# A change to a kernel

A Trainium2 kernel in raw Bass. Each change is traced through the code before it is run; then its result is given, and at the end why.

## The inputs

From the reference program:

~~~python
kernel_name = 'mk_early_fusion_embed_d1_tok_img1024_r4_a88a71'
~~~

The reference program's inputs, by name, type and shape:

~~~text
x: float32 [8, 64, 256, 4]
x_txt: int32 [8, 128]
L0_tok_Wq_w: float32 [64, 64]
L0_tok_Wq_b: float32 [64]
L0_tok_Wk_w: float32 [64, 64]
L0_tok_Wk_b: float32 [64]
L0_tok_Wv_w: float32 [64, 64]
L0_tok_Wv_b: float32 [64]
L0_tok_w_bias: float32 [256, 256]
L0_tok_out_w: float32 [256, 256]
L0_tok_out_b: float32 [256]
L0_tok_ln_g: float32 [256]
L0_tok_ln_b: float32 [256]
L0_tok_local_mask: bool [256, 256]
L0_txt_W_E: float32 [50257, 256]
L0_attn_Wq: float32 [256, 256]
L0_attn_bq: float32 [256]
L0_attn_Wk: float32 [256, 256]
L0_attn_bk: float32 [256]
L0_attn_Wv: float32 [256, 256]
L0_attn_bv: float32 [256]
L0_attn_Wo: float32 [256, 256]
L0_attn_bo: float32 [256]
L0_attn_emb_rel_k: float32 [1, 9, 16]
L0_attn_emb_rel_v: float32 [1, 9, 16]
L0_ffn_Wg: float32 [8, 256, 256]
L0_ffn_Wu: float32 [8, 256, 256]
L0_ffn_Wd: float32 [8, 256, 256]
L0_ffn_Wr: float32 [256, 8]
L0_ffn_temperature: float32 [1]
~~~

## The kernel

This version passes the check below. Parts that the changes do not touch are left out, as marked.

~~~python
from contextlib import ExitStack
import numpy as np
import concourse.bass as bass
from concourse import mybir
F32 = mybir.dt.float32
F32R = mybir.dt.float32r
BF16 = mybir.dt.bfloat16
I32 = mybir.dt.int32
U8 = mybir.dt.uint8
ALU = mybir.AluOpType
ACT = mybir.ActivationFunctionType
AX = mybir.AxisListType.X
P = 128
NB = 8
F, L, H = 64, 256, 4
E = H * F
KT = E // P
TXT = 128
T = L + TXT
TT = T // P
IT = L // P
AH, AD = 16, 16
WIN = 4
NJ = 2 * WIN + 1
NE = 8
# ... lines 26 to 28 left out
KST = SLOTS * AD
Q_PART = [0, 0, 1, 0, 2, 1]
K_PART = [0, 1, 0, 2, 0, 1]
BL = 32
WD_ = BL + 2 * WIN
ROW = WD_ * AH
BT = 64
WB = BT + 2 * WIN
ROWB = WB * AH
RJ = NJ * AH
# ... lines 39 to 43 left out
GRP = 4
PTS = 6
VC = AD + 1
EPS = 1e-5
ITEMS = AH * TT // 2
WINS = P // BL
# ... lines 50 to 61 stand in the diff
CENTER = float(np.float32(1.0 / np.e))
class Signal:
    def __init__(self, sem, n, unit=1, first=0):
        self.sem, self.n, self.unit, self.first = sem, n, unit, first
    def at(self, b, k):
        return b * (self.n * self.unit) + k * self.unit + self.first
def fusion_block(nc, a, out):
# ... lines 69 to 75 left out
    def sig(name, n, unit=1, first=0):
        return Signal(sem(name), n, unit, first)
    with ctx:
# ... lines 79 to 82 left out
        earlier = sb("earlier", [P, NE, NE])
# ... lines 84 to 87 left out
        out_w = sb("out_w", [P, KT, E])
        ln_g = sb("ln_g", [P, E])
        ln_b = sb("ln_b", [P, E])
        bv_all = sb("bv_all", [P, E])
        bo_all = sb("bo_all", [P, E])
        bq4 = sb("bq4", [P, KT])
        bk1 = sb("bk1", [P, KT])
        w_q = sb("w_q", [P, KT, E])
        w_k = sb("w_k", [P, KT, E])
        w_v = sb("w_v", [P, KT, E])
        w_o = sb("w_o", [P, KT, E])
        rel_k = sb("rel_k", [P, KT, NJ, AH])
        rel_v0 = sb("rel_v0", [P, AH, AD])
        rel_v1 = sb("rel_v1", [RJ - P, AH, AD])
        wg_hi = sb("wg_hi", [P, NE, KT, FI], F32R)
        wg_lo = sb("wg_lo", [P, NE, KT, FI], F32R)
        wu_hi = sb("wu_hi", [P, NE, KT, FI], F32R)
        wu_lo = sb("wu_lo", [P, NE, KT, FI], F32R)
        w_d = sb("w_d", [P, NE, FT, E])
        w_r = sb("w_r", [P, KT, NE])
        wr_hi = sb("wr_hi", [P, KT, NE], F32R)
        wr_lo = sb("wr_lo", [P, KT, NE], F32R)
# ... lines 110 to 112 left out
        txt_row = sb("txt_row", [P, E])
        hid = sb("hid", [P, TT, E])
# ... lines 115 to 121 left out
        o_sb = sb("o_sb", [P, AH // GRP, T])
        res = sb("res", [P, TT, E])
        x2_hi = sb("x2_hi", [P, KT, T], F32R)
        x2_lo = sb("x2_lo", [P, KT, T], F32R)
        wgt = sb("wgt", [P, TT, NE])
# ... lines 127 to 137 left out
        Z = sb("scratch", [P, ZF])
        def zone(start, *dims, rows=P):
            n = int(np.prod(dims))
            v = Z[0:rows, start:start + n]
            names = "abcd"[:len(dims)]
            if len(dims) > 1:
                v = v.rearrange(f"p ({' '.join(names)}) -> p {' '.join(names)}",
                                **{c: d for c, d in zip(names[1:], dims[1:])})
            return v
        p_t = zone(0, PTS, TT, TP)[:, :, :, PAD:PAD + T]
        ek, ekv = zone(0, IT, E), zone(512, IT, E)
        eq, dd, y_t = zone(1024, KT, L), zone(1536, KT, L), zone(2048, KT, L)
        xn = zone(4928, TT, E)
        xn_t = zone(5696, KT, T)
        qf, kf = zone(2304, KT, T), zone(3072, KT, T)
        rest = zone(4928, KT, T)
        rel_log = zone(3840, TT, RJ)
        parts = [Z[:, at:at + KT * T // 2].bitcast(BF16).rearrange("p (m t) -> p m t", m=KT)
                 for at in range(0, 6 * KT * T // 2, KT * T // 2)]
        rel_w = zone(0, TT, RJ)
        rwt0, rwt1 = zone(512, T), zone(896, T, rows=RJ - P)
        attn, attn_t = zone(1280, TT, E), zone(4800, KT, T)
        rden = zone(2048, TT, AH)
        xn2 = zone(5600, TT, E)
        rt = [zone(6400 + 32 * i, TT, NE) for i in range(9)]
        rsum = zone(6700, TT)
        rpair = zone(6720, TT, NE, NE)
        rpair2 = zone(6920, TT, NE, NE)
        emb_k_rows = zone(7640, NJ)
        emb_v_rows0, emb_v_rows1 = zone(7656, AD), zone(7672, AD)
        staged_w = [zone(n * NE // 2 * KT * FI, NE // 2, KT, FI) for n in range(2)]
        rel_log_b = Z[:, 4272:4272 + TT * RJ // 2].bitcast(BF16).rearrange("p (i r) -> p i r", i=TT)
        BAND_AT = ZF - TT * ROWB // 2
        band_t = Z[:, BAND_AT:ZF].bitcast(BF16).rearrange("p (i w h) -> p i w h", i=TT, h=AH)
# ... lines 172 to 177 stand in the diff
        d_band_s = nc.dram_tensor("d_band_s", [BAND], F32, kind="Internal").ap()
        d_band_w = nc.dram_tensor("d_band_w", [BAND], F32, kind="Internal").ap()
        def dram(t, offset, *dims):
            return bass.AP(tensor=t.tensor, offset=offset, ap=[list(d) for d in dims])
        loaded = [sem(f"loaded{g}") for g in range(3)]
# ... lines 183 to 214 left out
        win_done = sig("win_done", WINS * AH // 2)
        pv_done = sig("pv_done", AH // GRP)
        o_copied = sig("o_copied", AH // GRP)
        win_out = sig("win_out", 4, 16)
        relw_in = sig("relw_in", 3, 16)
# ... lines 220 to 227 stand in the diff
        res_ready = sig("res_ready", TT)
        ln3 = sig("ln3", 3 * TT)
        x2_pe, x2_hi_done, x2_lo_done = sig("x2_pe", 2), sig("x2_hi_done", 2), sig("x2_lo_done", 2)
        r_pe = sig("r_pe", 1)
        r_act = sig("r_act", 3)
        R_STEPS = 24
        r_dve = sig("r_dve", R_STEPS)
        gate_pe, up_pe = sig("gate_pe", NE * FT), sig("up_pe", NE * FT)
        silu_done = sig("silu_done", NE * FT)
        h_done = sig("h_done", NE * FT)
        down_pe = sig("down_pe", 2 * NE)
        acc_done = sig("acc_done", NE * TT, first=1)
        stored = sig("stored", 1, 16, first=16)
        units = [("gate", 0), ("up", 0), ("gate", 1), ("up", 1)]
        for e in range(NE):
            if e + 1 < NE:
                units += [("gate", 2 * e + 2), ("up", 2 * e + 2)]
            units += [("down", e, 0), ("down", e, 1)]
            if e + 1 < NE:
                units += [("gate", 2 * e + 3), ("up", 2 * e + 3)]
        after = {"up": "hidden", "down": "accumulate"}
# ... lines 249 to 251 left out
        def schedule(attention, ffn):
            left = list(units) if ffn else []
            steps = []
            late, owed = [], []
            seen = {"up": 0, "down": 0}
            def flush():
                while late:
                    steps.append(late.pop(0))
            def fill(n):
                for _ in range(min(n, len(left))):
# ... lines 262 to 268 stand in the diff
                        seen[unit[0]] += 1
# ... lines 270 to 276 stand in the diff
            for name, n in FILL_MIX:
                if name not in LATE_STEPS or ffn:
                    steps.append((name,))
                fill(n)
                if name == "mix_out" and not ffn:
                    steps.append(("prepare",))
            if not ffn:
                steps.append(("weights",))
            for n in range(ITEMS):
                steps.append(("maxima", n))
                fill(FILL_MAXIMA[n])
# ... lines 288 to 299 stand in the diff
                steps.append(("attend", n, dict(seen)))
                g, at = divmod(n - 7, 6)
                if g >= 0 and at < TT:
                    steps.append(("values", g, at, dict(seen)))
                if n >= 9 and (n - 9) % 6 == 0:
                    steps.append(("copy", (n - 9) // 6))
# ... lines 306 to 319 stand in the diff
                part = parts.get(step[0])
                if part is not None:
                    part(f if step[0] in LATE_STEPS else b, *step[1:])
            for s in schedule(True, False):
                do(s, 0, None)
# ... lines 325 to 329 left out
        def acc_of(parts):
            return TT * (parts // 2) + 2 * (parts % 2)
# ... lines 332 to 335 left out
        def _(sp):
            groups = [[
# ... lines 338 to 343 left out
                (wkv[F:F + 1, 0:F], a["L0_tok_Wk_b"].unsqueeze(0)),
                (wkv[F:F + 1, F:2 * F], a["L0_tok_Wv_b"].unsqueeze(0)),
                (wq_t[0:F, :], a["tok_wq_t"]), (wq_t[F:F + 1, :], a["L0_tok_Wq_b"].unsqueeze(0)),
# ... lines 347 to 366 left out
            for r in range(P // AD):
                groups[2].append((emb_k_rows[AD * r:AD * (r + 1)],
                                  a["L0_attn_emb_rel_k"].rearrange("o j d -> d (o j)")))
            for j in range(NJ):
                rows = slice(AH * j, AH * (j + 1)) if j < P // AH else slice(0, AH)
                at = emb_v_rows0 if j < P // AH else emb_v_rows1
                groups[2].append((at[rows], dram(emb_v, j * AD, (0, AH), (1, AD))))
            def load(g):
                assert len(groups[g]) == N_LOADS[g]
                with nc.allow_non_contiguous_dma(reason="small bias and embedding columns, once"):
                    for dst, src in groups[g]:
                        sp.dma_start(dst, src).then_inc(loaded[g], 16)
            load(0)
            def mix_in(b):
# ... lines 381 to 405 left out
            def project_rel(b):
# ... lines 407 to 412 left out
                def stack(st, base, order):
                    for n in range(SLOTS):
                        sp.dma_start(
                            st[AD * n:AD * (n + 1)],
                            d_parts[base + order[n]].rearrange("(h d) t -> d h t", d=AD)
# ... lines 418 to 423 left out
                for c in range(P // BT):
                    sp.dma_start(
                        dram(d_band_t, c * BT * ROWB, (ROWB + AH, BT), (P * ROWB, TT), (1, RJ)),
# ... lines 427 to 437 left out
                for i in range(TT):
                    sp.dma_start(
                        dram(d_band_s, LEAD + (i * P) * (ROW + AH) - WIN * ROW + WIN * AH,
                             (ROW + AH, P), (ROW, NJ), (1, AH)),
                        rel_log[:, i].rearrange("p (j h) -> p j h", j=NJ)).then_inc(rel_s_out.sem, 16)
# ... lines 443 to 452 left out
            def weights(b):
                sp.wait_ge(proj_pe.sem, proj_pe.at(b, 10))
                sp.wait_ge(consts, N_CONSTS)
                for n in range(4):
                    half = slice(n % 2 * NE // 2, (n % 2 + 1) * NE // 2)
# ... lines 458 to 461 left out
            def negate(b, half, seen):
                sp.wait_ge(neg_act.sem, neg_act.at(b, half + 1))
                sp.wait_ge(neg_dve.sem, neg_dve.at(b, half + 1))
                sp.dma_start(d_neg[half].rearrange("i h t -> h i t"), neg_max[:]
                             ).then_inc(neg_out.sem, 16)
# ... lines 467 to 473 stand in the diff
                        dram(d_band_w, LEAD + c * BPITCH, (ROW, BL), (P // BL * BPITCH, TT), (1, ROW)),
                        band_w[c * BL:(c + 1) * BL].rearrange("p i w h -> p i (w h)")
                    ).then_inc(win_out.sem, 16)
                sp.wait_ge(win_out.sem, win_out.at(b, 4))
                sp.wait_ge(pv_done.sem, pv_done.at(b, AH // GRP))
                for i in range(TT):
                    sp.dma_start(
                        rel_w[:, i].rearrange("p (j h) -> p j h", j=NJ),
                        dram(d_band_w, LEAD + (i * P) * (ROW + AH) - WIN * ROW + WIN * AH,
                             (ROW + AH, P), (ROW, NJ), (1, AH))).then_inc(relw_in.sem, 16)
            def store(f):
                sp.wait_ge(acc_done.sem, acc_done.at(f, NE * TT))
                sp.dma_start(out[f].rearrange("(i p) e -> p i e", p=P), res[:]).then_inc(stored.sem, 16)
            rounds(sp, {"mix_in": mix_in, "prepare": prepare, "project_rel": project_rel,
                        "weights": weights, "negate": negate, "turn_weights": windows_back,
# ... lines 489 to 491 left out
        def _(pe):
            def turn(dst, src, rows=P):
                return pe.transpose(dst, src, ident[0:rows, 0:rows])
            pe.wait_ge(loaded[0], 16 * N_LOADS[0])
            pe.wait_ge(ew_exp, 1)
            for si in range(IT):
                for ti in range(IT):
                    last = turn(S[:, si, ti * P:(ti + 1) * P],
                                Z[:, 1024 + ti * L + si * P:1024 + ti * L + (si + 1) * P])
                last.then_inc(ew_turned, 1)
            def mix_in(b):
# ... lines 503 to 515 left out
            def mix_sums(b):
# ... lines 517 to 519 left out
                for m in range(KT):
                    for i in range(IT):
                        mm = pe.matmul(O[:, m * L:(m + 1) * L], ek[:, i, m * P:(m + 1) * P],
# ... lines 523 to 530 left out
            def mix_out(b):
# ... lines 532 to 535 left out
                for i in range(IT):
                    for k in range(KT):
                        pe.matmul(S[:, 1, i * E:(i + 1) * E], y_t[:, k, i * P:(i + 1) * P], out_w[:, k, :],
                                  start=(k == 0), stop=False, skip_group_check=True)
                    for h in range(H):
                        mm = pe.matmul(S[:, 1, i * E + h * F:i * E + (h + 1) * F],
# ... lines 542 to 544 left out
            def turned(src, ready, steps, done, b, bank=0):
                pe.wait_ge(ready.sem, ready.at(b, steps))
                for k in range(KT):
                    for i in range(TT):
                        last = turn(S[:, bank + k, i * P:(i + 1) * P], src[:, i, k * P:(k + 1) * P])
                    last.then_inc(done.sem, 1)
            def turn_norm(b):
                turned(xn, ln2, 3 * TT, xt_pe, b)
            banks = [S[:, 2], S[:, 0], S[:, 1], O]
            def project_qk(b):
# ... lines 555 to 563 left out
            def project_rel(b):
                for i, copied in enumerate((2, 2, 4)):
                    pe.wait_ge(proj_act.sem, proj_act.at(b, copied))
                    for m in range(KT):
                        mm = pe.matmul(banks[i][:, 0:RJ], qf[:, m, i * P:(i + 1) * P],
# ... lines 569 to 571 left out
            def project_v(b):
                for i in range(TT):
                    pe.wait_ge(proj_act.sem, proj_act.at(b, 5 + i))
                    for k in range(KT):
                        mm = pe.matmul(banks[(3 + i) % 4][:, 0:E], xn_t[:, k, i * P:(i + 1) * P],
                                       w_v[:, k, :], start=(k == 0), stop=(k == KT - 1))
                    mm.then_inc(proj_pe.sem, 1)
            def maxima(b, n):
# ... lines 580 to 586 left out
                for l, (h, i) in enumerate(tiles_of(n)):
# ... lines 588 to 590 left out
                    for c in range(P // BT):
                        rows = slice(c * BT, (c + 1) * BT)
                        first, last = i * P + c * BT == 0, i * P + (c + 1) * BT == T
                        w0, w1 = (WIN if first else 0), (WB - WIN if last else WB)
# ... lines 595 to 603 left out
            def negate(b, half, seen):
                pe.wait_ge(max_done.sem, max_done.at(b, (half + 1) * ITEMS // 2))
                if seen["down"]:
                    pe.wait_ge(acc_done.sem, acc_done.at(b - 1, acc_of(seen["down"])))
                if half:
                    pe.wait_ge(neg_dve.sem, neg_dve.at(b, half))
                for i in range(TT):
                    last = turn(S[0:AH // 2, 5, i * P:(i + 1) * P],
                                maxima_sb[:, i, half * AH // 2:(half + 1) * AH // 2])
                last.then_inc(neg_pe.sem, 1)
            def negated(b, half):
                pe.wait_ge(neg_dve.sem, neg_dve.at(b, half + 1))
            def attend(b, n, seen):
# ... lines 617 to 621 left out
                if n == 2:
                    pe.wait_ge(neg_dve.sem, neg_dve.at(b, 2))
                    if seen["down"]:
                        pe.wait_ge(acc_done.sem, acc_done.at(b - 1, acc_of(seen["down"])))
                if n >= 3:
                    pe.wait_ge(exp_done.sem, exp_done.at(b, n - 2))
                for l, (h, i) in enumerate(tiles_of(n)):
# ... lines 629 to 631 left out
            def values(b, g, i, seen):
                if i == 0:
# ... lines 634 to 636 left out
                    elif seen["up"]:
                        pe.wait_ge(h_done.sem, h_done.at(b - 1, seen["up"]))
                for l in range(GRP):
                    h = GRP * g + l
                    mm = pe.matmul(S[32 * l:32 * l + VC, 6 + g % 2, 0:T], v_one[:, i, h, :],
                                   p_t[:, h % PTS, i, :], start=(i == 0), stop=(i == TT - 1),
# ... lines 643 to 677 stand in the diff
                for i in range(TT):
                    dst = D[:, i // 2, (i % 2) * E:(i % 2 + 1) * E]
                    for k in range(KT):
                        mm = pe.matmul(dst, attn_t[:, k, i * P:(i + 1) * P], w_o[:, k, :],
                                       start=(k == 0), stop=(k == KT - 1))
                    mm.then_inc(wo_pe.sem, 1)
            def turn_x2(b):
                turned(xn2, ln3, 3 * TT, x2_pe, b, 6)
            def router(b):
# ... lines 687 to 689 left out
                for i in range(TT):
                    n = 0
                    for xs, ws in ((x2_hi, wr_hi), (x2_hi, wr_lo), (x2_lo, wr_hi)):
                        for k in range(KT):
                            mm = pe.matmul(S[:, 5, i * NE:(i + 1) * NE], xs[:, k, i * P:(i + 1) * P],
# ... lines 695 to 697 left out
            def hidden_tile(f, n, dst, hi, lo, done, free):
# ... lines 699 to 702 left out
                for ws, xs in ((hi, x2_hi), (hi, x2_lo), (lo, x2_hi)):
                    for k in range(KT):
                        mm = pe.matmul(dst[:, 0:T], ws[:, e, k, m * P:(m + 1) * P], xs[:, k, :],
# ... lines 706 to 708 left out
            def gate(f, n):
                hidden_tile(f, n, G, wg_hi, wg_lo, gate_pe, silu_done)
            def up(f, n):
                hidden_tile(f, n, U, wu_hi, wu_lo, up_pe, h_done)
            def down(f, e, part):
# ... lines 714 to 717 left out
                if e:
                    pe.wait_ge(acc_done.sem, acc_done.at(f, acc_of(2 * e - 1 + part)))
                for i in ((0, 1), (2,))[part]:
                    for m in range(FT):
                        mm = pe.matmul(D[:, i // 2, (i % 2) * E:(i % 2 + 1) * E],
                                       hT[:, (FT * e + m) % 3, i * P:(i + 1) * P], w_d[:, e, m, :],
                                       start=(m == 0), stop=(m == FT - 1))
                mm.then_inc(down_pe.sem, 1)
            rounds(pe, {"mix_in": mix_in, "mix_sums": mix_sums, "mix_out": mix_out,
# ... lines 727 to 733 stand in the diff
        def _(act):
            act.wait_ge(wb_masked, 1)
            nc.scalar.activation(zone(1024, IT, L), zone(0, IT, L), ACT.Exp).then_inc(ew_exp, 1)
            act.wait_ge(ew_turned, IT)
            nc.scalar.activation(ew_t[:], S[:, 0:IT, 0:L], ACT.Copy).then_inc(ew_ready, 1)
            def mix_in(b):
# ... lines 740 to 747 left out
            def prepare(b):
                act.wait_ge(loaded[2], 16 * N_LOADS[2])
                nc.scalar.activation(bq4[:], bq4[:], ACT.Copy, scale=AD ** -0.5).then_inc(consts, 1)
                nc.scalar.activation(wr_hi[:], w_r[:], ACT.Copy).then_inc(wr_high, 1)
            def turn_norm(b):
                if not later(b):
                    act.wait_ge(consts, N_CONSTS)
                for k in range(KT):
                    act.wait_ge(xt_pe.sem, xt_pe.at(b, k + 1))
                    nc.scalar.activation(xn_t[:, k], S[:, k, 0:T], ACT.Copy).then_inc(xt_act.sem, 1)
            banks = [S[:, 2], S[:, 0], S[:, 1], O]
            def project_qk(b):
                for n in range(4):
                    act.wait_ge(proj_pe.sem, proj_pe.at(b, n + 1))
                    dst, bias, scale = (qf, bq4, AD ** -0.5) if n < 2 else (kf, bk1, 1.0)
                    nc.scalar.activation(dst[:, n % 2], banks[n][:, 0:T], ACT.Identity,
                                         bias=bias[:, n % 2:n % 2 + 1], scale=scale
                                         ).then_inc(proj_act.sem, 1)
                    if n == 1:
                        act.wait_ge(proj_act.sem, proj_act.at(b, 2))
                        nc.scalar.activation(parts[0], qf, ACT.Copy).then_inc(proj_act.sem, 1)
            def project_rel(b):
                for i in range(TT):
                    act.wait_ge(proj_pe.sem, proj_pe.at(b, 5 + i))
                    nc.scalar.activation(rel_log[:, i], banks[i][:, 0:RJ], ACT.Copy
                                         ).then_inc(proj_act.sem, 1)
                act.wait_ge(proj_act.sem, proj_act.at(b, 5))
                nc.scalar.activation(parts[3], kf, ACT.Copy).then_inc(proj_act.sem, 1)
                act.wait_ge(proj_act.sem, proj_act.at(b, 8))
                nc.scalar.activation(rel_log_b, rel_log, ACT.Copy).then_inc(proj_act.sem, 1)
            def weights(b):
                for n in range(4):
                    hi = (wg_hi, wu_hi)[n // 2]
                    act.wait_ge(gu_loaded[n], 16)
                    nc.scalar.activation(hi[:, n % 2 * NE // 2:(n % 2 + 1) * NE // 2], staged_w[n % 2],
                                         ACT.Copy).then_inc(gu_high, 1)
            def negate(b, half, seen):
# ... lines 785 to 789 left out
                nc.scalar.activation(neg_max[:, 0], S[0:AH // 2, 5, 0:T], ACT.Copy, scale=-1.0
                                     ).then_inc(neg_act.sem, 1)
            def attend(b, n, seen):
# ... lines 793 to 796 left out
                if h >= PTS and n % 3 == 0:
                    act.wait_ge(pv_done.sem, pv_done.at(b, (h - PTS) // GRP + 1))
                    act.wait_ge(win_done.sem, win_done.at(b, WINS * ((h - PTS) // 2 + 1)))
                s0 = h % PTS
                dst = p_t[:, s0:s0 + 2, i, :] if h2 > h else p_t[:, s0, 0:2, :]
                c0 = 2 * (n % 3)
                nc.scalar.activation(dst, S[:, c0:c0 + 2, PAD:PAD + T], ACT.Exp).then_inc(exp_done.sem, 1)
# ... lines 804 to 814 stand in the diff
                    nc.scalar.activation(attn_t[:, k], S[:, k, 0:T], ACT.Copy).then_inc(at_act.sem, 1)
            def turn_x2(b):
                for k in range(KT):
                    act.wait_ge(x2_pe.sem, x2_pe.at(b, k + 1))
                    nc.scalar.activation(x2_hi[:, k], S[:, 6 + k, 0:T], ACT.Copy).then_inc(x2_hi_done.sem, 1)
            def router(b):
                act.wait_ge(r_pe.sem, r_pe.at(b, 1))
                nc.scalar.activation(rt[0], S[:, 5, 0:TT * NE].rearrange("p (i e) -> p i e", i=TT),
                                     ACT.Exp, scale=neg_temp[:]).then_inc(r_act.sem, 1)
                act.wait_ge(r_dve.sem, r_dve.at(b, R_DIST))
                nc.scalar.activation(rt[4], rt[3], ACT.Exp, scale=-1.0 / 0.1).then_inc(r_act.sem, 1)
                nc.scalar.activation(rt[5], rt[3], ACT.Exp, scale=-1.0 / 0.3).then_inc(r_act.sem, 1)
            def gate(f, n):
# ... lines 828 to 831 left out
            rounds(act, {"mix_in": mix_in, "prepare": prepare, "turn_norm": turn_norm,
                         "project_qk": project_qk, "project_rel": project_rel, "weights": weights,
                         "negate": negate, "attend": attend, "copy": copy, "turn_weights": turn_weights,
                         "turn_attn": turn_attn, "turn_x2": turn_x2, "router": router, "gate": gate})
        @block.vector
        def _(dve):
# ... lines 838 to 840 left out
            dve.memset(spare[:, 3:4], 0.0).then_inc(acc_done.sem, 1)
            dve.wait_ge(loaded[0], 16 * N_LOADS[0])
            dve.tensor_copy(zone(1024, IT, L), Z[:, 512:640].bitcast(U8).rearrange("p (i s) -> p i s", i=IT)
                            ).then_inc(mask_float, 1)
            dve.wait_ge(mask_float, 1)
            dve.tensor_tensor(zone(0, IT, L), zone(0, IT, L), zone(1024, IT, L), ALU.mult
# ... lines 847 to 858 left out
            def norm(b, sg, rooted, src, dst, tiles):
                dve.wait_ge(rooted.sem, rooted.at(b, 2))
                for i in range(tiles):
                    dve.tensor_scalar(dst(i), src(i), mv[:, i, 0:1], rstd[:, i:i + 1], ALU.subtract,
                                      ALU.mult).then_inc(sg.sem, 1)
            def mix_in(b):
                for i in range(IT):
                    dve.wait_ge(mix_act.sem, mix_act.at(b, i + 1))
                    dve.tensor_tensor(ekv[:, i].rearrange("p (h d) -> p h d", h=H),
                                      ek[:, i].rearrange("p (h d) -> p h d", h=H),
                                      S[:, i].rearrange("p (h c) -> p h c", h=H)[:, :, F:2 * F],
                                      ALU.mult).then_inc(mix_dve.sem, 1)
            def mix_sums(b):
                dve.wait_ge(mix_act.sem, mix_act.at(b, 3))
                dve.wait_ge(mix_pe.sem, mix_pe.at(b, 4))
                dve.scalar_tensor_tensor(dd.rearrange("p m t -> p (m t)"), eq.rearrange("p m t -> p (m t)"),
                                         1.0, O[:, 0:KT * L], ALU.add, ALU.mult).then_inc(mix_dve.sem, 1)
                dve.wait_ge(mix_dve.sem, mix_dve.at(b, 3))
                dve.reciprocal(dd, dd).then_inc(mix_dve.sem, 1)
                dve.wait_ge(mix_pe.sem, mix_pe.at(b, 5))
                dve.wait_ge(mix_dve.sem, mix_dve.at(b, 4))
                dve.tensor_tensor(y_t.rearrange("p m t -> p (m t)"), S[:, 0, 0:KT * L],
                                  dd.rearrange("p m t -> p (m t)"), ALU.mult).then_inc(mix_dve.sem, 1)
            def mixed(i):
                return S[:, 1, i * E:(i + 1) * E]
            def mix_out(b):
                dve.wait_ge(mix_pe.sem, mix_pe.at(b, 7))
                stats(b, mix_dve, 5, mixed, IT)
            def mix_norm(b):
                norm(b, mix_dve, mix_root, mixed, lambda i: hid[:, i], IT)
            def prepare(b):
                dve.wait_ge(loaded[2], 16 * N_LOADS[2])
                for m in range(KT):
                    dve.tensor_tensor(rel_k[:, m], emb_k_rows.unsqueeze(2).broadcast_to([P, NJ, AH]),
                                      head_of_row[:, m].unsqueeze(1).broadcast_to([P, NJ, AH]), ALU.mult
                                      ).then_inc(consts, 1)
                for dst, rows, n in ((rel_v0, emb_v_rows0, P), (rel_v1, emb_v_rows1, RJ - P)):
                    dve.tensor_tensor(dst[:], rows[0:n].unsqueeze(1).broadcast_to([n, AH, AD]),
                                      head_of_rel[0:n].unsqueeze(2).broadcast_to([n, AH, AD]), ALU.mult
                                      ).then_inc(consts, 1)
                dve.reciprocal(neg_temp[:], neg_temp[:]).then_inc(temp_inverse, 1)
                dve.wait_ge(temp_inverse, 1)
                dve.tensor_scalar(neg_temp[:], neg_temp[:], -1.0, None, ALU.mult).then_inc(consts, 1)
# ... lines 902 to 905 left out
            def norm_stats(b):
                dve.wait_ge(hid_ready.sem, hid_ready.at(b, 5))
                stats(b, ln2, 0, lambda i: hid[:, i], TT)
            def turn_norm(b):
                norm(b, ln2, ln2_root, lambda i: hid[:, i], lambda i: xn[:, i], TT)
            banks = [O, S[:, 2], S[:, 0]]
            def project_rel(b):
                for n, (src, p3) in enumerate(((qf, parts[0:3]), (kf, parts[3:6]))):
# ... lines 914 to 922 left out
            def project_v(b):
                for i in range(TT):
                    dve.wait_ge(proj_pe.sem, proj_pe.at(b, 8 + i))
                    dve.tensor_tensor(v_one[:, i, :, 0:AD],
                                      banks[i][:, 0:E].rearrange("p (h d) -> p h d", h=AH),
                                      bv_all[:].rearrange("p (h d) -> p h d", h=AH), ALU.add
                                      ).then_inc(v_done.sem, 1)
            def maxima(b, n):
                dve.wait_ge(max_pe.sem, max_pe.at(b, n + 1))
                (h, i), (h2, _) = tiles_of(n)
                dst = maxima_sb[:, i, h:h + 2] if h2 > h else maxima_sb[:, 0:2, h]
                c0 = 2 * (n % 2)
                dve.tensor_reduce(dst, S[:, c0:c0 + 2, PAD:PAD + T], AX, ALU.max).then_inc(max_done.sem, 1)
            def negate(b, half, seen):
                dve.wait_ge(neg_act.sem, neg_act.at(b, half + 1))
                dve.scalar_tensor_tensor(neg_max[:, 1], S[0:AH // 2, 5, 0:T], -1.0, neg_max[:, 0],
                                         ALU.mult, ALU.subtract).then_inc(neg_dve.sem, 1)
            def attend(b, n, seen):
# ... lines 941 to 944 left out
                for c in range(P // BL):
                    rows = slice(c * BL, (c + 1) * BL)
                    at = 2 * (n % 3) * 512 + PAD + i * P + c * BL - WIN
                    win = bass.AP(tensor=S, offset=S[rows].offset + at,
                                  ap=[[S[rows].ap[0][0], BL], [512 if h2 > h else 512 + P, 2], [1, WD_]])
# ... lines 950 to 968 stand in the diff
                for i in range(TT):
                    dve.wait_ge(wo_pe.sem, wo_pe.at(b, max(i + 1, 2)))
                    src = D[:, i // 2, (i % 2) * E:(i % 2 + 1) * E]
                    dve.tensor_tensor(res[:, i], src, hid[:, i], ALU.add).then_inc(res_ready.sem, 1)
                dve.wait_ge(res_ready.sem, res_ready.at(b, TT))
                stats(b, ln3, 0, lambda i: res[:, i], TT)
            def turn_x2(b):
# ... lines 976 to 980 left out
            def stepper(b, k):
                def step(ins):
                    k[0] += 1
                    ins.then_inc(r_dve.sem, 1)
                    dve.wait_ge(r_dve.sem, r_dve.at(b, k[0]))
                return step
            ex, inh, zone_, dist, w, fb, rank, fbw = rt[0:8]
            def router(b):
                k = [0]
                step = stepper(b, k)
                dve.wait_ge(r_act.sem, r_act.at(b, 1))
                step(dve.tensor_scalar(inh, ex, 1.0, None, ALU.add))
                step(dve.reciprocal(inh, inh))
                step(dve.tensor_scalar(dist, inh, CENTER, None, ALU.subtract))
                step(dve.scalar_tensor_tensor(dist, dist, -1.0, dist, ALU.mult, ALU.max))
# ... lines 996 to 1010 stand in the diff
                step(dve.tensor_tensor(rpair, other, own, ALU.is_equal))
                step(dve.tensor_tensor(rpair, rpair, low, ALU.mult))
# ... lines 1013 to 1018 stand in the diff
                step(dve.reciprocal(rt[8][:, :, 0], rt[8][:, :, 0]))
                step(dve.tensor_tensor(fbw, fbw, each(rt[8][:, :, 0]), ALU.mult))
                dve.memset(spare[:, 0:1], 0.0)
                step(dve.copy_predicated(w, each(rsum.bitcast(I32)), fbw))
                step(dve.tensor_reduce(rt[8][:, :, 1], w, AX, ALU.add))
                step(dve.tensor_scalar(rt[8][:, :, 1], rt[8][:, :, 1], 1e-8, None, ALU.max))
                step(dve.reciprocal(rt[8][:, :, 1], rt[8][:, :, 1]))
                step(dve.tensor_tensor(wgt[:], w, each(rt[8][:, :, 1]), ALU.mult))
                assert k[0] == R_STEPS
            def hidden(f, n):
# ... lines 1029 to 1032 left out
                dve.tensor_tensor(hT[:, n % 3], silu[:], U[:, 0:T], ALU.mult).then_inc(h_done.sem, 1)
            def accumulate(f, e, part):
                dve.wait_ge(down_pe.sem, down_pe.at(f, 2 * e + part + 1))
                if e and part == 0:
                    dve.wait_ge(acc_done.sem, acc_done.at(f, TT * e))
                for i in ((0, 1), (2,))[part]:
                    dve.scalar_tensor_tensor(res[:, i], D[:, i // 2, (i % 2) * E:(i % 2 + 1) * E],
                                             wgt[:, i, e:e + 1], res[:, i], ALU.mult, ALU.add
                                             ).then_inc(acc_done.sem, 1)
# ... lines 1042 to 1049 stand in the diff
            for n, (dst, value) in enumerate(((one, 1.0), (eps, EPS), (neg_half, -0.5),
                                              (root_e, float(E) ** 0.5))):
                nc.gpsimd.memset(dst[:], value).then_inc(pool_consts, 1)
            nc.gpsimd.memset(v_one[:], 1.0).then_inc(pool_consts, 1)
            nc.gpsimd.memset(Z[:, NE * KT * FI:4928], 0.0).then_inc(pool_consts, 1)
# ... lines 1055 to 1057 left out
            def root(b, stats, steps, done, tiles):
                pool.wait_ge(stats.sem, stats.at(b, steps))
                nc.gpsimd.tensor_tensor(rstd[:, 0:tiles], mv[:, 0:tiles, 1], eps[:].broadcast_to([P, tiles]),
                                        ALU.add).then_inc(done.sem, 1)
                pool.wait_ge(done.sem, done.at(b, 1))
                nc.gpsimd.tensor_tensor(rstd[:, 0:tiles], rstd[:, 0:tiles],
                                        neg_half[:].broadcast_to([P, tiles]), ALU.pow
                                        ).then_inc(done.sem, 1)
            def mix_in(b):
# ... lines 1067 to 1069 left out
                nc.gpsimd.tensor_tensor(spare[:, 1:2], one[:], one[:], ALU.mult)
# ... lines 1071 to 1073 left out
            def mix_sums(b):
# ... lines 1075 to 1077 left out
                nc.gpsimd.tensor_tensor(hid[:, IT], txt_row[:], root_e[:].broadcast_to([P, E]), ALU.mult
                                        ).then_inc(hid_ready.sem, 1)
            def mix_out(b):
                root(b, mix_dve, 5 + 2 * IT, mix_root, IT)
            def mix_norm(b):
                if not later(b):
                    pool.wait_ge(loaded[1], 16 * N_LOADS[1])
                for i in range(IT):
                    pool.wait_ge(mix_dve.sem, mix_dve.at(b, 5 + 2 * IT + 1 + i))
                    nc.gpsimd.tensor_tensor(hid[:, i], hid[:, i], ln_g[:], ALU.mult).then_inc(hid_ready.sem, 1)
                    pool.wait_ge(hid_ready.sem, hid_ready.at(b, 2 + 2 * i))
                    nc.gpsimd.tensor_tensor(hid[:, i], hid[:, i], ln_b[:], ALU.add).then_inc(hid_ready.sem, 1)
            def norm_stats(b):
                root(b, ln2, 2 * TT, ln2_root, TT)
            def project_rel(b):
# ... lines 1093 to 1095 left out
                nc.gpsimd.tensor_tensor(hid[:], hid[:], bo_all[:].unsqueeze(1).broadcast_to([P, TT, E]),
                                        ALU.add).then_inc(hid_bo.sem, 1)
            def weights(b):
                for n in range(4):
                    hi, lo = ((wg_hi, wg_lo), (wu_hi, wu_lo))[n // 2]
                    half = slice(n % 2 * NE // 2, (n % 2 + 1) * NE // 2)
# ... lines 1102 to 1105 left out
            def attend(b, n, seen):
# ... lines 1107 to 1115 left out
                for c in range(P // BL):
                    rows = slice(c * BL, (c + 1) * BL)
                    if c or pair:
                        pool.wait_ge(win_done.sem, win_done.at(b, WINS * pair + c))
# ... lines 1120 to 1124 left out
                    nc.gpsimd.tensor_tensor(
                        band_w[rows, :, :, 2 * pair:2 * pair + 2].rearrange("p i w h -> p h i w"), win,
                        one[rows].unsqueeze(2).unsqueeze(3).broadcast_to([BL, 2, TT, WD_]), ALU.mult
                    ).then_inc(win_done.sem, 1)
            def residual(b):
# ... lines 1130 to 1162 left out
~~~

## The check

Each version is built for the chip and then run in the instruction-level simulator with its race detector on. The run must end, and the outputs must be finite and agree with the reference within bounds. A version can fail by a data race, a semaphore race, a deadlock, NaN or inf, wrong values, a read of memory that it has not written, or a refusal by the build. The simulator fills memory that was never written with NaN and refuses most reads of bytes that still belong to an earlier tile.

## Change 1, to the kernel above

~~~diff
--- before.py
+++ after.py
@@ -50,12 +50,12 @@
 N_LOADS = (9, 4, 13 + P // AD + NJ)
 N_ZERO = 7
 N_CONSTS = 8
-FILL_MIX = [("residual", 0), ("mix_in", 0), ("turn_x2", 0), ("mix_sums", 0), ("router", 1), ("mix_out", 2),
-            ("router_rest", 2), ("mix_norm", 3), ("norm_stats", 2), ("turn_norm", 2), ("project_qk", 2),
-            ("project_rel", 1), ("project_v", 11)]
+FILL_MIX = [("residual", 0), ("mix_in", 0), ("turn_x2", 0), ("mix_sums", 0), ("router", 1), ("mix_out", 1),
+            ("router_zone", 1), ("mix_norm", 1), ("router_rank", 1), ("norm_stats", 1), ("router_pick", 1),
+            ("turn_norm", 2), ("project_qk", 2), ("project_rel", 1), ("project_v", 11)]
 FILL_MAXIMA = [1, 1, 0] * 8
 FILL_NEGATE = 4
-FILL_OUT = [("turn_outputs", 2), ("turn_weights", 3), ("rel_values", 5), ("turn_attn", 0)]
+FILL_OUT = [("turn_outputs", 2), ("turn_weights", 3), ("rel_values", 2), ("turn_attn", 3)]
 R_DIST = 4
 ZONE_LO = float(np.float32(0.5 - np.log(4.0 / 3.0)))
 ZONE_HI = 0.5
@@ -172,6 +172,7 @@
         S = ps("S", [P, 8, 512])
         O, G, U = S[:, 3], S[:, 6], S[:, 7]
         D = S[:, 4:6]
+        REL_TILES = ((2, S[:, 5, 0:E]), (0, O[:, 0:E]), (1, O[:, E:2 * E]))
         d_parts = nc.dram_tensor("d_parts", [6, E, T], BF16, kind="Internal").ap()
         d_neg = nc.dram_tensor("d_neg", [2, 2, AH // 2, T], BF16, kind="Internal").ap()
         d_band_t = nc.dram_tensor("d_band_t", [T * ROWB], BF16, kind="Internal").ap()
@@ -220,8 +221,7 @@
         rw_pe, rw_act = sig("rw_pe", 2), sig("rw_act", 2)
         ot_pe = sig("ot_pe", TT)
         or_pe = sig("or_pe", TT)
-        att_dve = sig("att_dve", 3 * TT)
-        att_mid = sig("att_mid", TT)
+        att_dve = sig("att_dve", 3 * TT + 1)
         at_pe, at_act = sig("at_pe", 2), sig("at_act", 2)
         wo_pe = sig("wo_pe", TT)
         hid_bo = sig("hid_bo", 1)
@@ -262,7 +262,7 @@
                     unit = left.pop(0)
                     flush()
                     if owed and unit[0] == "down" and unit[2]:
-                        steps.append(("negated", owed.pop()))
+                        steps.append(owed.pop())
                     steps.append(unit)
                     if unit[0] in after:
                         late.append((after[unit[0]],) + unit[1:])
@@ -270,7 +270,7 @@
             if not attention:
                 steps += [("residual",), ("turn_x2",), ("router",)]
                 fill(3)
-                steps += [("router_rest",)]
+                steps += [("router_zone",), ("router_rank",), ("router_pick",)]
                 fill(len(left))
                 flush()
                 return steps + [("store",)]
@@ -288,12 +288,12 @@
                 if n == ITEMS // 2 + 1:
                     flush()
                     steps.append(("negate", 0, dict(seen)))
-                    owed.append(0)
+                    owed.append(("negated", 0))
             if not ffn:
                 steps.append(("weights_ready",))
             flush()
             steps.append(("negate", 1, dict(seen)))
-            owed[:] = [1]
+            owed[:] = [("negated", 1)]
             fill(FILL_NEGATE)
             flush()
             for n in range(ITEMS):
@@ -306,14 +306,19 @@
             last = AH // GRP - 1
             steps += [("values", last, i, dict(seen)) for i in range(TT)] + [("copy", last)]
             for name, n in FILL_OUT:
-                steps.append((name,))
+                if name == "turn_weights":
+                    flush()
+                    steps.append((name, dict(seen)))
+                    owed[:] = [("weights_turned",)]
+                else:
+                    steps.append((name,))
                 fill(n)
             fill(len(left))
             flush()
             if ffn:
                 steps.append(("store",))
             return steps
-        LATE_STEPS = ("residual", "turn_x2", "router", "router_rest", "gate", "up", "down", "hidden",
+        LATE_STEPS = ("residual", "turn_x2", "router", "router_zone", "router_rank", "router_pick", "gate", "up", "down", "hidden",
                       "accumulate", "store")
         def rounds(engine, parts):
             def do(step, b, f):
@@ -467,7 +472,7 @@
                 sp.wait_ge(neg_out.sem, neg_out.at(b, half + 1))
                 sp.dma_start(q_st[KST:KST + 2, half * AH // 2:(half + 1) * AH // 2], d_neg[half]
                              ).then_inc(neg_in[half].sem, 16)
-            def windows_back(b):
+            def windows_back(b, seen):
                 sp.wait_ge(win_done.sem, win_done.at(b, WINS * AH // 2))
                 for c in range(P // BL):
                     sp.dma_start(
@@ -643,35 +648,33 @@
                                    skip_group_check=True)
                 if i == TT - 1:
                     mm.then_inc(pv_done.sem, 1)
-            def turn_weights(b):
-                pe.wait_ge(relw_in.sem, relw_in.at(b, TT))
-                for i in range(TT):
-                    last = turn(O[:, i * P:(i + 1) * P], rel_w[:, i, 0:P])
-                last.then_inc(rw_pe.sem, 1)
-                for i in range(TT):
-                    last = turn(S[0:RJ - P, 0, i * P:(i + 1) * P], rel_w[:, i, P:RJ])
-                last.then_inc(rw_pe.sem, 1)
             def turn_outputs(b):
                 pe.wait_ge(o_copied.sem, o_copied.at(b, AH // GRP))
-                for i in (1, 2):
+                for i in range(TT):
                     for g in range(AH // GRP):
                         last = turn(S[:, i, g * P:(g + 1) * P], o_sb[:, g, i * P:(i + 1) * P])
                     last.then_inc(ot_pe.sem, 1)
+            def turn_weights(b, seen):
+                pe.wait_ge(att_dve.sem, att_dve.at(b, 2 * TT + 1))
+                for i in range(TT):
+                    last = turn(O[:, i * P:(i + 1) * P], rel_w[:, i, 0:P])
+                last.then_inc(rw_pe.sem, 1)
+                if seen["down"]:
+                    pe.wait_ge(acc_done.sem, acc_done.at(b - 1, acc_of(seen["down"])))
+                for i in range(TT):
+                    last = turn(S[0:RJ - P, 5, i * P:(i + 1) * P], rel_w[:, i, P:RJ])
+                last.then_inc(rw_pe.sem, 1)
+            def weights_turned(b):
+                pe.wait_ge(att_dve.sem, att_dve.at(b, 2 * TT + 2))
             def rel_values(b):
                 pe.wait_ge(rw_act.sem, rw_act.at(b, 2))
-                for g in range(AH // GRP):
-                    last = turn(S[:, 0, g * P:(g + 1) * P], o_sb[:, g, 0:P])
-                last.then_inc(ot_pe.sem, 1)
-                for n, i in enumerate((1, 2, 0)):
-                    if n:
-                        pe.wait_ge(att_dve.sem, att_dve.at(b, 3 * (n - 1) + 1))
-                    pe.matmul(O[:, 0:E], rwt0[:, i * P:(i + 1) * P],
-                              rel_v0[:].rearrange("p h d -> p (h d)"), start=True, stop=False)
-                    pe.matmul(O[:, 0:E], rwt1[:, i * P:(i + 1) * P],
-                              rel_v1[:].rearrange("p h d -> p (h d)"), start=False, stop=True
-                              ).then_inc(or_pe.sem, 1)
+                for i, dst in REL_TILES:
+                    pe.matmul(dst, rwt0[:, i * P:(i + 1) * P], rel_v0[:].rearrange("p h d -> p (h d)"),
+                              start=True, stop=False)
+                    pe.matmul(dst, rwt1[:, i * P:(i + 1) * P], rel_v1[:].rearrange("p h d -> p (h d)"),
+                              start=False, stop=True).then_inc(or_pe.sem, 1)
             def turn_attn(b):
-                turned(attn, att_dve, 3 * TT, at_pe, b)
+                turned(attn, att_dve, 3 * TT + 1, at_pe, b)
             def residual(b):
                 pe.wait_ge(at_act.sem, at_act.at(b, 2))
                 pe.wait_ge(acc_done.sem, acc_done.at(b - 1, NE * TT))
@@ -727,7 +730,7 @@
                         "turn_norm": turn_norm, "project_qk": project_qk, "project_rel": project_rel,
                         "project_v": project_v, "maxima": maxima, "weights_ready": weights_ready, "negate": negate,
                         "negated": negated, "attend": attend, "values": values, "turn_weights": turn_weights,
-                        "turn_outputs": turn_outputs, "rel_values": rel_values, "turn_attn": turn_attn,
+                        "weights_turned": weights_turned, "turn_outputs": turn_outputs, "rel_values": rel_values, "turn_attn": turn_attn,
                         "residual": residual, "turn_x2": turn_x2, "router": router, "gate": gate,
                         "up": up, "down": down})
         @block.scalar
@@ -804,11 +807,11 @@
             def copy(b, g):
                 act.wait_ge(pv_done.sem, pv_done.at(b, g + 1))
                 nc.scalar.activation(o_sb[:, g], S[:, 6 + g % 2, 0:T], ACT.Copy).then_inc(o_copied.sem, 1)
-            def turn_weights(b):
+            def turn_weights(b, seen):
                 act.wait_ge(rw_pe.sem, rw_pe.at(b, 1))
                 nc.scalar.activation(rwt0, O[:, 0:T], ACT.Copy).then_inc(rw_act.sem, 1)
                 act.wait_ge(rw_pe.sem, rw_pe.at(b, 2))
-                nc.scalar.activation(rwt1, S[0:RJ - P, 0, 0:T], ACT.Copy).then_inc(rw_act.sem, 1)
+                nc.scalar.activation(rwt1, S[0:RJ - P, 5, 0:T], ACT.Copy).then_inc(rw_act.sem, 1)
             def turn_attn(b):
                 for k in range(KT):
                     act.wait_ge(at_pe.sem, at_pe.at(b, k + 1))
@@ -950,19 +953,24 @@
                     band = (band_s[rows, i, :, h:h + 2].rearrange("p w h -> p h w") if h2 > h
                             else band_s[rows, 0:2, :, h])
                     dve.tensor_tensor(win, win, band, ALU.add).then_inc(sc_add.sem, 1)
+            def turn_outputs(b):
+                for i in range(TT):
+                    dve.wait_ge(ot_pe.sem, ot_pe.at(b, i + 1))
+                    heads = S[:, i].rearrange("p (h d) -> p h d", h=AH)
+                    dve.reciprocal(rden[:, i], heads[:, :, AD]).then_inc(att_dve.sem, 1)
+                    dve.wait_ge(att_dve.sem, att_dve.at(b, 2 * i + 1))
+                    dve.tensor_tensor(attn[:, i].rearrange("p (h d) -> p h d", h=AH), heads[:, :, 0:AD],
+                                      rden[:, i].unsqueeze(2).broadcast_to([P, AH, AD]), ALU.mult
+                                      ).then_inc(att_dve.sem, 1)
+            def turn_weights(b, seen):
+                dve.wait_ge(relw_in.sem, relw_in.at(b, TT))
+                by_j = rel_w.rearrange("p i (j h) -> p i j h", j=NJ)
+                dve.tensor_tensor(by_j, by_j, rden.unsqueeze(2).broadcast_to([P, TT, NJ, AH]), ALU.mult
+                                  ).then_inc(att_dve.sem, 1)
             def rel_values(b):
-                for n, i in enumerate((1, 2, 0)):
-                    dve.wait_ge(or_pe.sem, or_pe.at(b, n + 1))
-                    dve.wait_ge(ot_pe.sem, ot_pe.at(b, n + 1))
-                    heads = S[:, i].rearrange("p (h d) -> p h d", h=AH)
-                    dve.tensor_copy(attn[:, i], O[:, 0:E]).then_inc(att_dve.sem, 1)
-                    dve.reciprocal(rden[:, i], heads[:, :, AD]).then_inc(att_dve.sem, 1)
-                    dve.wait_ge(att_dve.sem, att_dve.at(b, 3 * n + 2))
-                    av = attn[:, i].rearrange("p (h d) -> p h d", h=AH)
-                    dve.tensor_tensor(av, av, heads[:, :, 0:AD], ALU.add).then_inc(att_mid.sem, 1)
-                    dve.wait_ge(att_mid.sem, att_mid.at(b, n + 1))
-                    dve.tensor_tensor(av, av, rden[:, i].unsqueeze(2).broadcast_to([P, AH, AD]), ALU.mult
-                                      ).then_inc(att_dve.sem, 1)
+                for n, (i, rel) in enumerate(REL_TILES):
+                    dve.wait_ge(or_pe.sem, or_pe.at(b, 1 if n == 0 else TT))
+                    dve.tensor_tensor(attn[:, i], attn[:, i], rel, ALU.add).then_inc(att_dve.sem, 1)
             def residual(b):
                 dve.wait_ge(stored.sem, stored.at(b - 1, 1))
                 dve.wait_ge(hid_bo.sem, hid_bo.at(b, 1))
@@ -996,15 +1004,16 @@
                 assert k[0] == R_DIST
                 step(dve.tensor_scalar(zone_, inh, ZONE_HI, None, ALU.is_le))
                 step(dve.scalar_tensor_tensor(zone_, inh, ZONE_LO, zone_, ALU.is_ge, ALU.mult))
-            def router_rest(b):
-                k = [R_DIST + 2]
-                step = stepper(b, k)
-                def each(x):
-                    return x.unsqueeze(2).broadcast_to([P, TT, NE])
+            def each(x):
+                return x.unsqueeze(2).broadcast_to([P, TT, NE])
+            def router_zone(b):
+                step = stepper(b, [R_DIST + 2])
                 dve.wait_ge(r_act.sem, r_act.at(b, 3))
                 step(dve.tensor_tensor(w, w, zone_, ALU.mult))
                 step(dve.tensor_reduce(rsum, w, AX, ALU.add))
                 step(dve.tensor_scalar(rsum, rsum, 1e-8, None, ALU.is_lt))
+            def router_rank(b):
+                step = stepper(b, [R_DIST + 5])
                 other = fb.unsqueeze(2).broadcast_to([P, TT, NE, NE])
                 own = fb.unsqueeze(3).broadcast_to([P, TT, NE, NE])
                 low = earlier[:].unsqueeze(1).broadcast_to([P, TT, NE, NE])
@@ -1013,6 +1022,9 @@
                 step(dve.tensor_tensor(rpair2, other, own, ALU.is_gt))
                 step(dve.tensor_tensor(rpair, rpair, rpair2, ALU.add))
                 step(dve.tensor_reduce(rank, rpair, AX, ALU.add))
+            def router_pick(b):
+                k = [R_DIST + 10]
+                step = stepper(b, k)
                 step(dve.scalar_tensor_tensor(fbw, rank, 2.0, fb, ALU.is_lt, ALU.mult))
                 step(dve.tensor_reduce(rt[8][:, :, 0], fbw, AX, ALU.add))
                 step(dve.tensor_scalar(rt[8][:, :, 0], rt[8][:, :, 0], 1e-8, None, ALU.max))
@@ -1042,8 +1054,10 @@
             rounds(dve, {"mix_in": mix_in, "mix_sums": mix_sums, "mix_out": mix_out, "mix_norm": mix_norm,
                          "prepare": prepare, "norm_stats": norm_stats, "turn_norm": turn_norm,
                          "project_rel": project_rel, "project_v": project_v, "maxima": maxima,
-                         "negate": negate, "attend": attend, "rel_values": rel_values, "residual": residual,
-                         "turn_x2": turn_x2, "router": router, "router_rest": router_rest,
+                         "negate": negate, "attend": attend, "turn_outputs": turn_outputs,
+                         "turn_weights": turn_weights, "rel_values": rel_values, "residual": residual,
+                         "turn_x2": turn_x2, "router": router, "router_zone": router_zone,
+                         "router_rank": router_rank, "router_pick": router_pick,
                          "hidden": hidden, "accumulate": accumulate})
         @block.gpsimd
         def _(pool):
~~~

### Trace

1. Hunks in order.
   - `FILL_MIX` and `FILL_OUT` are re-tuned, and `router_rest` splits into zone, rank and pick.
   - `REL_TILES` puts relative-value outputs in bank 5 and the two halves of O (bank 3).
   - `att_dve` grows to 3*TT+1 = 10 per round, and `att_mid` goes.
   - `owed` now holds whole steps. `turn_weights` flushes, takes `seen`, and owes `weights_turned`.
   - SP's `windows_back` takes `seen`.
   - PE: `turn_outputs` does all three tiles into banks 0, 1, 2. `turn_weights` waits on `att_dve` and uses banks 3 and 5. `weights_turned` is a new wait. `rel_values` writes three tiles.
   - ACT reads bank 5 for `rwt1`.
   - DVE: new `turn_outputs` and `turn_weights`, shorter `rel_values`, router in three parts.

2. Router split. `router` ends at R_DIST+2 = 6 steps. Zone starts at 6 and makes 3, giving 9 = R_DIST+5. Rank makes 5, giving 14 = R_DIST+10. Pick makes fbw, reduce, max, reciprocal, tensor_tensor, copy_predicated, reduce, max, reciprocal, wgt = 10, giving 24 = `R_STEPS`. The assertion holds, and the `step` wait after each instruction is kept. Only `wgt`, written last in pick, is needed by `accumulate`.

3. Is `wgt` ready in time? Before `router_pick`, fills are 1+1+1+1+1+1 = 6 units: gate0, up0, gate1, up1, gate2, up2. The first down is unit 6, filled after pick. DVE's queue puts `accumulate` after pick, and pick's final `step` waits for its own increment. This closes.

4. `att_dve` counts. DVE `turn_outputs` adds two per tile: 6. DVE `turn_weights` adds one: 7 = 2*TT+1, which PE `turn_weights` awaits. `rel_values` adds three: 8, 9, 10. `turn_attn` waits for 10. In `turn_outputs`, reciprocal i raises the count to 2i+1 and the wait is for 2i+1, with earlier multiplies on the same in-order queue, so the value is the right one. The reads of `rden` in `turn_weights` follow the wait for 5, which covers the third reciprocal.

5. Banks. PE bank 5 is written by the `rwt1` transposes after `acc_done` covers every down so far. `rel_values` reuses it after `rw_act` 2, which covers the ACT read. O gets tiles 0 and 1 as separate start/stop groups in disjoint columns, one finished before the other begins. `first_mm` of the second clears bits, not data, so tile 0's finished sum stays. DVE waits for `or_pe` = TT before reading O, so no PE write to bank 3 is in flight then. The bank 5 read after `or_pe` 1 meets PE writes only in bank 3. Later downs in bank 5 need a guard: that is `weights_turned`.

6. Where does the owed step fall? Units: 4 + 7*6 + 2 = 48. `FILL_MIX` now sums 7+2+2+1+11 = 23, `FILL_MAXIMA` 16, `FILL_NEGATE` 4: 43 are used. Block e=6 is units 40..45: gate14, up14, down(6,0), down(6,1), gate15, up15. Units 46 and 47 are down(7,0), down(7,1). After `turn_outputs`, fill(2) takes 43 and 44; the owed `negated` pops before down(6,1). After `turn_weights`, fill(3) takes 45, 46, 47. Unit 47 has `unit[2]` = 1, so `("weights_turned",)` is emitted there, ahead of `rel_values`.

7. PE then executes `pe.wait_ge(att_dve.sem, att_dve.at(b, 2 * TT + 2))`, that is 8 in the round. Count 8 comes from the first add in DVE `rel_values`, which waits for `or_pe` 1, raised by PE `rel_values`, later in PE's own queue. This is a cycle. It needs an attention round with an FFN. In round 0 `schedule(True, False)` leaves `left` empty and the owed step is never emitted, so the hang belongs to the first round that carries both, b = 1.

8. Is anything met in round 0? The moved DVE writes need their memory checked. `attn` is `zone(1280, TT, E)`: Z columns 1280..2047. `rden` is 2048..2095. `p_t = zone(0, PTS, TT, TP)` starts at 0 with 6 slots. TP is at least T = 384 plus padding, and for a width near 392 each slot is about 1176 columns, so slot 1 is about 1176..2351. Both DVE targets lie in slot 1. Head 13 uses slot 13 % 6 = 1, pair 6.

9. Readers of slot 1: PE `values` for g = 3, and the Pool window copies into `band_w`. The exact Pool `win` address is in left-out lines, but ACT waits for `win_done.at(b, WINS * ((h - PTS) // 2 + 1))` before overwriting a `p_t` slot, which shows that the copies signalled by `win_done` read `p_t`.

10. What waits precede the new writes? DVE `turn_outputs` waits for `ot_pe`. PE gets there after `o_copied` 4, ACT after `pv_done` 4, and PE after the exps. That covers the PE reads. For Pool, ACT's largest wait is at h = 14: (14-6)//2+1 = 5 pairs, 20 windows (WINS = 4). Pair 6 is windows 25..28, signalled by counts that only SP's `windows_back` awaits (`WINS * AH // 2` = 32).

11. In the former code, DVE `rel_values` waited for `or_pe`. PE had passed `rw_act`, hence `rw_pe`, hence `relw_in`, which SP raises only after `win_done` 32. The removed route ordered these writes after every window read. Now `relw_in` is awaited by DVE only in `turn_weights`, after `attn` and `rden` have been written. DVE `attend` has left-out lines 941 to 944, but its printed work is on S and `band_s`, not on the Pool's windows of `p_t`. No printed wait orders Pool's pair-6 read before the DVE write.

12. The engines are unsynchronized apart from semaphores, as the Trainium skill's architecture page states, so Pool trailing behind is a real possibility: four windows per pair run one after another there. Even when Pool finishes early, nothing orders the two accesses.

13. `rel_w` at 0..431 and `rwt0` at 512 are written after `win_done` 32, directly or through `relw_in`. The three-dimensional view and broadcast for the in-place `rel_w` multiply are both SBUF operands and legal.

14. Ranking. Two faults stand: an unordered Pool read against a DVE write of `p_t` slot 1, present already in round 0, and a certain PE/DVE cycle in round 1. The race should be met first, when the detector sees the first `rden` or `attn` write of round 0. If it is not reported there, the run should stop in the deadlock.

Verdict before the run: it fails with a data race (chance of passing: 3 in 100).

### Result

The version failed with a data race.

~~~text
RaceCondition: Single-core race (core 0)
WRITE(scratch) without proper synchronization with prior op READ(scratch) which is Pool instruction #56, but this WRITE is only synchronized with Pool instructions through #48.
Prior Instruction I-3774 :  PL TensorTensor wait:S[win_done]>=27 out=[dt.float32@band_w_set+184332:[[1920, 32], [1, 2], [16, 120]]] in=[dt.float32@scratch_set+786528:[[8192, 32], [1176, 2], [520, 3], [1, 40]], dt.float32@one_set+96:[[1, 32], [0, 2], [0, 3], [0, 40]]] op=AluOpType.mult  update:S[win_done]++1
Current Instruction I-2793 : DVE TensorTensor wait:S[att_dve]>=1 out=[dt.float32@scratch_set+1280:[[8192, 128], [1, 256]]] in=[dt.float32@S_set:[[4096, 128], [32, 16], [1, 16]], dt.float32@scratch_set+2048:[[8192, 128], [1, 16], [0, 16]]] op=AluOpType.mult  update:S[att_dve]++1
~~~

## Trying a fix

Step 10 found this: Pool #56 is pair 6's window 28 (`win_done` >= 27), while I-2793 writes `attn` for tile 0, synchronized only through #48. DVE must wait for `win_done` before its writes. Step 7's cycle is broken by putting `down(7, 1)` after `rel_values`, so two units follow `turn_weights`.

~~~diff
--- before.py
+++ after.py
@@ -56,5 +56,5 @@
 FILL_MAXIMA = [1, 1, 0] * 8
 FILL_NEGATE = 4
-FILL_OUT = [("turn_outputs", 2), ("turn_weights", 3), ("rel_values", 2), ("turn_attn", 3)]
+FILL_OUT = [("turn_outputs", 2), ("turn_weights", 2), ("rel_values", 2), ("turn_attn", 3)]
 R_DIST = 4
 ZONE_LO = float(np.float32(0.5 - np.log(4.0 / 3.0)))
@@ -955,4 +955,5 @@
                     dve.tensor_tensor(win, win, band, ALU.add).then_inc(sc_add.sem, 1)
             def turn_outputs(b):
+                dve.wait_ge(win_done.sem, win_done.at(b, WINS * AH // 2))
                 for i in range(TT):
                     dve.wait_ge(ot_pe.sem, ot_pe.at(b, i + 1))
~~~

The wait for 32 windows precedes every write to `attn` and `rden`. Units 45 and 46 now follow `turn_weights`, and unit 47, the only remaining write to bank 5, comes after `rel_values`, where count 8 can arrive and proves that bank read. `accumulate` of `down(7, 1)` then also follows the DVE adds. No semaphore total changes. The left-out guards of the scratch area in the next round are the main remaining risk. Chance of passing: 86 in 100.

The patched version passed the check.

The run confirms that the two hunks together pass; neither ran alone, nor did the cycle, and the patched version was not run on a chip. The patch cures the race. Its wait for 32 windows also covers pair 7, which reads slots 2 and 3 (columns 2352..4703) and touches neither `attn` nor `rden`, so by the addresses a wait for 28 would order these writes (not run). "`win_done` before its writes" is no must: `relw_in` would also serve. "the only remaining write to bank 5": false, since `rel_values` itself, `residual` and `router` write it later.

## Why change 1 failed

The rule comes from the Trainium skill's architecture overview: engines run in parallel and only semaphores order them. Before the change, DVE's wait for `or_pe` led back through `relw_in` to all 32 windows. On partitions 96..127 the two accesses share columns 1280..1311. A chip could be harmed too: a late Pool would copy attention outputs into `band_w` as probabilities (not run).

The trace in hindsight. The forecast was right. Steps 8, 9 and 11 decided it, with the count of 20 windows in step 10. The message confirms the guessed TP: 1176 = 3 × 392.

Step 10, "counts that only SP's `windows_back` awaits": false, since Pool itself waits for 25 to 28 by `win_done.at(b, WINS * pair + c)`; the message's `wait:S[win_done]>=27` is one of these.
Step 14, "the first `rden` or `attn` write": false for `rden`. Its columns 2048..2095 miss pair 6's slot-1 reads (1176..1311, 1696..1831, 2216..2351), so the first conflict is `attn[:, 0]`.

The step 7 deadlock recounts correctly, but it was not run. The patched version keeps `weights_turned` and moves unit 47, with its wait, behind `rel_values`.
Step 9 rested on Pool's left-out lines; the message settles them.

To carry over. When a write into scratch space shared with another buffer moves earlier in a step order, list the waits it used to stand behind and check that the new ones still cover, on every engine, each earlier access to the bytes it writes, up to the last count that signals one.
